# A change to a kernel

A Trainium2 kernel in Tile for eight cores. Each change is traced through the code before it is run; then its result is given, and at the end why.

## The inputs

From the reference program:

~~~python
kernel_name = 'mk_seq_preln_d1_jaxref_r4_24ad5a'
_drawn_inputs = setup_float32
def setup_float32(seed: int=0):
    np.random.seed(seed)
    _w = jnp.asarray
    def _L0_attn_setup():
        import jax, jax.numpy as jnp
        import numpy as np
        import math
        DIM = 256
        NUM_HEADS = 16
        HEAD_DIM = DIM // NUM_HEADS
        MAX_BIAS = 8.0
        SCALE = HEAD_DIM ** (-0.5)
        def _alibi_slopes(n):
            def pow2(n):
                start = 2.0 ** (-2.0 ** (-(math.log2(n) - 3)))
                return [start * start ** i for i in range(n)]
            if math.log2(n).is_integer():
                return pow2(n)
            c = 2 ** math.floor(math.log2(n))
            return pow2(c) + _alibi_slopes(2 * c)[0::2][:n - c]
        def _rotate_half(t):
            t1, t2 = jnp.split(t, 2, axis=-1)
            return jnp.concatenate([-t2, t1], axis=-1)
        key = jax.random.key(0)
        k1, k2, k3, k4 = jax.random.split(key, 4)
        B, N, C = (2, 512, DIM)
        x = jax.random.normal(k1, (B, N, C), dtype=jnp.float32)
        qkv_w = jax.random.normal(k2, (3 * C, C), dtype=jnp.float32) * C ** (-0.5)
        proj_w = jax.random.normal(k3, (C, C), dtype=jnp.float32) * C ** (-0.5)
        proj_b = jax.random.normal(k4, (C,), dtype=jnp.float32) * 0.01
        slopes = jnp.asarray(np.array(_alibi_slopes(NUM_HEADS), dtype=np.float32))
        return {'x': x, 'qkv_w': qkv_w, 'proj_w': proj_w, 'proj_b': proj_b, 'slopes': slopes}
    _L0_attn_in = _L0_attn_setup()
    def _L0_ffn_setup():
        import jax, jax.numpy as jnp
        import numpy as np
        key = jax.random.key(0)
        k1, k2, k3, k4, k5 = jax.random.split(key, 5)
        d_in, d_out, r = (256, 256, 32)
        x = jax.random.normal(k1, (8, 2048, d_in), dtype=jnp.float32)
        W = jax.random.normal(k2, (d_out, d_in), dtype=jnp.float32) * (1.0 / np.sqrt(d_in))
        b = jax.random.normal(k3, (d_out,), dtype=jnp.float32) * 0.01
        V_r = jax.random.normal(k4, (d_in, r), dtype=jnp.float32) * (1.0 / np.sqrt(d_in))
        C = jax.random.normal(k5, (d_out, r), dtype=jnp.float32) * (1.0 / np.sqrt(r))
        return {'x': x, 'W': W, 'b': b, 'V_r': V_r, 'C': C}
    _L0_ffn_in = _L0_ffn_setup()
    _d = {'L0_attn_x': _L0_attn_in['x'], 'L0_attn_qkv_w': _L0_attn_in['qkv_w'], 'L0_attn_proj_w': _L0_attn_in['proj_w'], 'L0_attn_proj_b': _L0_attn_in['proj_b'], 'L0_attn_slopes': _L0_attn_in['slopes'], 'L0_ffn_W': _L0_ffn_in['W'], 'L0_ffn_b': _L0_ffn_in['b'], 'L0_ffn_V_r': _L0_ffn_in['V_r'], 'L0_ffn_C': _L0_ffn_in['C']}
    _x0 = _d['L0_attn_x']
    _d['L0_attn_x'] = jax.random.normal(jax.random.fold_in(jax.random.key(0), 1), (32, 512, 256), dtype=_x0.dtype)
    del _x0
    return _d
def setup_float32(seed=0):
    import zlib
    import numpy as np
    out = dict(_drawn_inputs(seed))
    spreads = {}
    factors = {'L0_attn_proj_b': 6.307, 'L0_ffn_b': 8.0}
    for name, (base, spread) in spreads.items():
        noise = np.random.default_rng([zlib.crc32(name.encode()), seed]).standard_normal(out[name].shape)
        drawn = base * np.exp(spread * noise) if base else spread * noise
        out[name] = jnp.asarray(drawn.astype(out[name].dtype))
    for name, factor in factors.items():
        out[name] = (out[name] * factor).astype(out[name].dtype)
    return out
def setup_inputs():
    return {k: jnp.asarray(v).astype(jnp.bfloat16) for k, v in setup_float32(0).items()}
~~~

## The kernel

This version passes the check below.

~~~python
import numpy as np
import ml_dtypes
from contextlib import ExitStack
import concourse.bass as bass
import concourse.tile as tile
from concourse import mybir
F32 = mybir.dt.float32
BF16 = mybir.dt.bfloat16
ALU = mybir.AluOpType
ACTF = mybir.ActivationFunctionType
ET = mybir.EngineType
NB = 4
H = 16
D = 16
C = 256
S = 512
NBLK = 4
G = 4
P = 128
RING = 48
EPS = 1e-5
NU = NB * G * 16
STEPS = []
while sum(STEPS) < NU:
    STEPS.append(min(3 - len(STEPS) % 2, NU - sum(STEPS)))
NT = len(STEPS)
SHIFT = 6.0
DIAG = 66.0
RC_MIN = 1e-35
RC_MAX = 1e4
G_MAX = 19.0
N_OK = NB * G * NBLK * 4 + G
FORCE_SLOW = False
PARTS = [(0, 2), (2, 1), (3, 1)]
def input_shard_spec():
    return {"L0_attn_x": (("core_a", "core_b", "hbm"), None, None)}
def _trig_table():
    inv_freq = 1.0 / 10000.0 ** (np.arange(0, D, 2, dtype=np.float32) / D)
    freqs = np.arange(S, dtype=np.float32)[:, None] * inv_freq[None, :].astype(np.float32)
    cos = np.tile(np.cos(freqs), (1, 2))
    sin = np.sin(freqs)
    trig = np.concatenate([cos, -sin, sin], axis=1).astype(np.float32)
    trig = trig.reshape(NBLK, P, 32).transpose(1, 0, 2).reshape(P, -1)
    k = np.arange(P, dtype=np.float32)
    m = np.minimum(k[:, None] - k[None, :], 0.0)
    return np.ascontiguousarray(np.concatenate([trig, m], axis=1).astype(np.float32))
def _feature_table():
    tok = np.arange(S)
    qb = tok // P
    rel = (tok % P).astype(np.float32)
    f = np.zeros((S, 2, 32), np.float32)
    for kb in range(3):
        after = (qb > kb).astype(np.float32)
        here = (qb == kb).astype(np.float32)
        f[:, 0, 16 + kb] = -after
        f[:, 1, 16 + kb] = here * (P - rel)
        f[:, 0, 19 + kb] = -after * rel
        f[:, 1, 19 + kb] = here
        f[:, 0, 22 + kb] = -after * P * (qb - kb - 1)
        f[:, 1, 22 + kb] = here
    for kb in range(4):
        here = (qb == kb).astype(np.float32)
        f[:, 0, 25 + kb] = here
        f[:, 1, 25 + kb] = -4.0 * DIAG * here
    f[:, 0, 29] = 1.0
    f[:, 1, 29] = -4.0 * SHIFT
    t = np.broadcast_to(f.reshape(NBLK, P, 2, 1, 32), (NBLK, P, 2, 4, 32))
    t = t.transpose(1, 0, 2, 3, 4).reshape(P, -1)
    return np.ascontiguousarray(t).astype(ml_dtypes.bfloat16)
def kernel(tc: tile.TileContext, ins: dict, outs: list) -> None:
    nc = tc.nc
    with ExitStack() as es:
        _build(tc, nc, ins, outs[0], es)
def _build(tc, nc, ins, out_d, es):
    x_d = ins["L0_attn_x"]
    groups = [list(range(8))]
    cpool = es.enter_context(tc.tile_pool(name="const", bufs=1))
    xpool = es.enter_context(tc.tile_pool(name="xp", bufs=3))
    wpool = es.enter_context(tc.tile_pool(name="work", bufs=2))
    spool = es.enter_context(tc.tile_pool(name="spsum", bufs=1, space=bass.MemoryType.PSUM))
    mpool = es.enter_context(tc.tile_pool(name="mpsum", bufs=3, space=bass.MemoryType.PSUM))
    ident_d = nc.inline_tensor(np.eye(P, dtype=np.float32).astype(ml_dtypes.bfloat16), name="ident_c")
    mask_d = nc.inline_tensor(np.kron(np.eye(8), np.ones((16, 16))).astype(ml_dtypes.bfloat16), name="mask_c")
    trig_d = nc.inline_tensor(_trig_table(), name="trig_c")
    feat_d = nc.inline_tensor(_feature_table(), name="feat_c")
    x_t = {}
    def load_x(b):
        x_t[b] = xpool.tile([P, NBLK, C], BF16, name="x_t")
        nc.sync.dma_start(out=x_t[b][:], in_=x_d[b].rearrange("(k p) c -> p k c", p=P))
    load_x(0)
    ident = cpool.tile([P, P], BF16, name="ident")
    nc.scalar.dma_start(out=ident[:], in_=ident_d[:])
    wq_nat = cpool.tile([P, 6, C], BF16, name="wq_nat")
    wq_v = ins["L0_attn_qkv_w"].rearrange("(j p) c -> p j c", p=P)
    nc.scalar.dma_start(out=wq_nat[:], in_=wq_v)
    trig = cpool.tile([P, NBLK * 32 + P], F32, name="trig")
    nc.sync.dma_start(out=trig[:], in_=trig_d[:])
    sl = cpool.tile([P, H], BF16, name="sl")
    nc.sync.dma_start(out=sl[:], in_=ins["L0_attn_slopes"][:].partition_broadcast(P))
    qk_tok = []
    for g in range(G):
        t = cpool.tile([P, NBLK, 2, 4, 32], BF16, name=f"qk_tok{g}")
        nc.sync.dma_start(out=t[:].rearrange("p a b c d -> p (a b c d)"), in_=feat_d[:])
        qk_tok.append(t)
    pw_nat = cpool.tile([P, 2, C], BF16, name="pw_nat")
    nc.sync.dma_start(out=pw_nat[:], in_=ins["L0_attn_proj_w"].rearrange("(j p) c -> p j c", p=P))
    fw_nat = cpool.tile([P, 2, C], BF16, name="fw_nat")
    nc.sync.dma_start(out=fw_nat[:], in_=ins["L0_ffn_W"].rearrange("(j p) c -> p j c", p=P))
    vc_nat = cpool.tile([P, 2, 2, 32], BF16, name="vc_nat")
    nc.sync.dma_start(out=vc_nat[:, 0], in_=ins["L0_ffn_V_r"].rearrange("(j p) r -> p j r", p=P))
    nc.sync.dma_start(out=vc_nat[:, 1], in_=ins["L0_ffn_C"].rearrange("(j p) r -> p j r", p=P))
    hmask = cpool.tile([P, P], BF16, name="hmask")
    nc.sync.dma_start(out=hmask[:], in_=mask_d[:])
    brow = cpool.tile([P, 2, 2, C], BF16, name="brow")
    one0 = cpool.tile([P, P], BF16, name="one0")
    ones = cpool.tile([P, 1], BF16, name="ones")
    nc.gpsimd.memset(ones[:], 1.0)
    neghalf = cpool.tile([P, NBLK], F32, name="neghalf")
    nc.gpsimd.memset(neghalf[:], -0.5)
    v_aug = [cpool.tile([P, NBLK, H, 32], BF16, name=f"v_aug{i}") for i in range(2)]
    p_ring = cpool.tile([P, RING, S], BF16, name="p_ring")
    e_t = cpool.tile([P, H, P], BF16, name="e_t")
    a_t = cpool.tile([P, H], F32, name="a_t")
    a4 = cpool.tile([P, H], BF16, name="a4")
    wT = cpool.tile([P, 2, 3 * C], BF16, name="wT")
    pT = cpool.tile([P, 2, C], BF16, name="pT")
    fT = cpool.tile([P, 2, C], BF16, name="fT")
    warm = cpool.tile([P, 1], F32, name="warm")
    diag_c = cpool.tile([P, 1], F32, name="diag_c")
    nc.gpsimd.memset(diag_c[:], DIAG)
    rc_all = cpool.tile([P, NB, G, NBLK, 4], F32, name="rc_all")
    cnt = cpool.tile([P, 3], F32, name="cnt")
    tv = trig[:, 0 : NBLK * 32].rearrange("p (k t) -> p k t", k=NBLK)
    mtab = trig[:, NBLK * 32 : NBLK * 32 + P]
    def bank_bf(w=1024):
        return mpool.tile([P, w], BF16, name="ps_bf", tag="m")
    def bank_f():
        return mpool.tile([P, 512], F32, name="ps_f", tag="m")
    lnt = {}
    def ln_st(key, src, k):
        if key not in lnt:
            n = src.shape[1]
            st = wpool.tile([P, n, 6], F32, name=f"st{n}")
            mv = wpool.tile([P, n, 2], F32, name=f"mv{n}")
            ve = wpool.tile([P, n], F32, name=f"ve{n}")
            rs = wpool.tile([P, n], F32, name=f"rs{n}")
            lnt[key] = (st, mv, ve, rs)
        nc.vector.bn_stats(out=lnt[key][0][:, k, :], in_=src[:, k, :])
    def ln_ag(key):
        st, mv, ve, rs = lnt[key]
        n = st.shape[1]
        for k in range(n):
            nc.vector.bn_aggr(out=mv[:, k, :], in_=st[:, k, :])
        nc.vector.tensor_scalar(out=ve[:], in0=mv[:, :, 1], scalar1=EPS, scalar2=None, op0=ALU.add)
    def ln_pow(key):
        st, mv, ve, rs = lnt[key]
        nc.gpsimd.tensor_tensor(out=rs[:], in0=ve[:], in1=neghalf[:, 0 : st.shape[1]], op=ALU.pow)
    def ln_nm(key, src, dst, k):
        st, mv, ve, rs = lnt[key]
        nc.vector.tensor_scalar(out=dst[:, k, :], in0=src[:, k, :], scalar1=mv[:, k, 0:1],
                                scalar2=rs[:, k : k + 1], op0=ALU.subtract, op1=ALU.mult)
    def ln_all(key, src, dst):
        n = src.shape[1]
        for k in range(n):
            ln_st(key, src, k)
        ln_ag(key)
        ln_pow(key)
        for k in range(n):
            ln_nm(key, src, dst, k)
    def transpose_tok(src, dst):
        n = src.shape[1]
        ps = bank_bf()
        for k in range(n):
            for cc in range(2):
                o = (cc * n + k) * P
                nc.tensor.transpose(ps[:, o : o + P], src[:, k, cc * P : (cc + 1) * P], ident[:])
        nc.vector.tensor_copy(dst[:], ps[:, 0 : 2 * n * P].rearrange("p (a b) -> p a b", a=2))
    xn_t, xT, qkT, o_tok = {}, {}, {}, {}
    def A1_norm(b, k):
        if k == 0:
            xn_t[b] = wpool.tile([P, NBLK, C], BF16, name="xn")
        ln_nm(("x", b), x_t[b], xn_t[b], k)
    def A2(b):
        xT[b] = wpool.tile([P, 2, S], BF16, name="xT")
        transpose_tok(xn_t.pop(b), xT[b])
    def A3(b, g):
        ps = bank_f()
        for k in range(NBLK):
            for cc in range(2):
                nc.tensor.matmul(ps[:, k * P : (k + 1) * P], lhsT=xT[b][:, cc, k * P : (k + 1) * P],
                                 rhs=wT[:, cc, g * P : (g + 1) * P], start=cc == 0, stop=cc == 1)
        pv = ps[:].rearrange("p (k h d) -> p k h d", k=NBLK, d=D)
        t1 = wpool.tile([P, NBLK, 8, D], BF16, name="t1")
        t2 = wpool.tile([P, NBLK, 8, D], BF16, name="t2")
        nc.vector.tensor_tensor(out=t1[:], in0=pv, in1=tv[:, :, 0:16].unsqueeze(2).to_broadcast([P, NBLK, 8, D]),
                                op=ALU.mult)
        nc.vector.tensor_tensor(out=t2[:, :, :, 0:8], in0=pv[:, :, :, 8:16],
                                in1=tv[:, :, 16:24].unsqueeze(2).to_broadcast([P, NBLK, 8, 8]), op=ALU.mult)
        nc.vector.tensor_tensor(out=t2[:, :, :, 8:16], in0=pv[:, :, :, 0:8],
                                in1=tv[:, :, 24:32].unsqueeze(2).to_broadcast([P, NBLK, 8, 8]), op=ALU.mult)
        nc.vector.tensor_tensor(out=qk_tok[g][:].rearrange("p k w r e -> p k (w r) e")[:, :, :, 0:16],
                                in0=t1[:], in1=t2[:], op=ALU.add)
    def A4(b, half):
        ps = bank_f()
        for kk in range(2):
            k = half * 2 + kk
            for cc in range(2):
                nc.tensor.matmul(ps[:, kk * C : (kk + 1) * C], lhsT=xT[b][:, cc, k * P : (k + 1) * P],
                                 rhs=wT[:, cc, 512:768], start=cc == 0, stop=cc == 1)
        nc.vector.tensor_copy(v_aug[b % 2][:, half * 2 : half * 2 + 2, :, 0:16],
                              ps[:].rearrange("p (k h d) -> p k h d", k=2, d=D))
    def A5(b, g):
        ps = bank_bf()
        for w in range(2):
            for k in range(NBLK):
                o = w * S + k * P
                nc.tensor.transpose(ps[:, o : o + P], qk_tok[g][:, k, w].rearrange("p r e -> p (r e)"), ident[:])
        qkT[b, g] = wpool.tile([P, 2, S], BF16, name="qkT", bufs=8)
        nc.vector.tensor_copy(qkT[b, g][:], ps[:].rearrange("p (a b) -> p a b", a=2))
    units = []
    where = {}
    for b in range(NB):
        if b < NB - 1:
            for g in range(G):
                for kb in range(NBLK):
                    for r in range(4):
                        for qb in range(NBLK):
                            where[b, g, r, kb, qb] = (len(units), qb * P)
                        units.append((b, g, r, [(kb, 0, S)]))
        else:
            for q0, qn in PARTS:
                kn = 4 // qn
                for g in range(G):
                    first = (q0 // kn) * kn
                    for k0 in [first] + [k for k in range(0, NBLK, kn) if k != first]:
                        kbs = [q0] + [k for k in range(k0, k0 + kn) if k != q0] if qn == 1 else range(k0, k0 + kn)
                        for r in range(4):
                            segs = []
                            for i, kb in enumerate(kbs):
                                for q in range(qn):
                                    where[b, g, r, kb, q0 + q] = (len(units), (i * qn + q) * P)
                                segs.append((kb, q0 * P, qn * P))
                            units.append((b, g, r, segs))
    def qk_triple(t):
        u0 = sum(STEPS[:t])
        n = STEPS[t]
        ps = spool.tile([P, 3 - t % 2, S], F32, name=f"ps_s{3 - t % 2}")
        nseg = max(len(units[u0 + i][3]) for i in range(n))
        for j in range(nseg):
            for i in range(n):
                b, g, r, segs = units[u0 + i]
                if j >= len(segs):
                    continue
                kt = qkT[b, g]
                kb, q0, qn = segs[j]
                nc.tensor.matmul(ps[:, i, j * qn : (j + 1) * qn],
                                 lhsT=kt[32 * r : 32 * r + 32, 1, kb * P : (kb + 1) * P],
                                 rhs=kt[32 * r : 32 * r + 32, 0, q0 : q0 + qn], start=True, stop=True)
        s0 = u0 % RING
        m = min(n, RING - s0)
        nc.scalar.activation(out=p_ring[:, s0 : s0 + m, :], in_=ps[:, 0:m, :], func=ACTF.Exp, scale=0.25)
        if m < n:
            nc.scalar.activation(out=p_ring[:, 0 : n - m, :], in_=ps[:, m:n, :], func=ACTF.Exp, scale=0.25)
    def diag(u):
        b, g, r, segs = units[u]
        s = u % RING
        ev = e_t[:, 4 * g : 4 * g + 4, :]
        offs = []
        o = 0
        for kb, q0, qn in segs:
            if q0 <= kb * P < q0 + qn:
                offs.append(o + kb * P - q0)
            o += qn
        for o in offs:
            blk = p_ring[:, s : s + 4, o : o + P]
            nc.gpsimd.tensor_tensor(out=blk, in0=blk, in1=ev, op=ALU.mult)
    avb = {}
    def AV(b, g, qbs, key):
        if key not in avb:
            avb[key] = mpool.tile([P, NBLK, 4, 32], F32, name="ps_o", tag="m")
        ps = avb[key]
        for qb in qbs:
            for r in range(4):
                for kb in range(NBLK):
                    u, o = where[b, g, r, kb, qb]
                    nc.tensor.matmul(ps[:, qb, r, :], lhsT=p_ring[:, u % RING, o : o + P],
                                     rhs=v_aug[b % 2][:, kb, 4 * g + r, :], start=kb == 0, stop=kb == NBLK - 1)
    def AVn(b, g, q0, qn, key):
        ps = avb.pop(key)
        rc = rc_all[:, b, g, q0 : q0 + qn, :]
        nc.vector.reciprocal(rc, ps[:, q0 : q0 + qn, :, 16])
        ot = o_tok[b, q0]
        nc.vector.tensor_tensor(
            out=ot[:, :, 64 * g : 64 * g + 64].rearrange("p k (r d) -> p k r d", d=D),
            in0=ps[:, q0 : q0 + qn, :, 0:16], in1=rc.unsqueeze(3).to_broadcast([P, qn, 4, D]), op=ALU.mult)
    oT, y_t, hn_t, hT, mine = {}, {}, {}, {}, {}
    def C_ot(b, q0, qn):
        oT[b, q0] = wpool.tile([P, 2, qn * P], BF16, name=f"oT{qn}", bufs=1 if qn == 2 else 2)
        transpose_tok(o_tok.pop((b, q0)), oT[b, q0])
    def proj_half(src, wt, bias, res, dst, dst0, kn):
        ps = bank_f()
        nc.tensor.matmul(ps[:, 0 : kn * C], lhsT=one0[:], rhs=brow[:, bias, 0:kn, :].rearrange("p k c -> p (k c)"),
                         start=True, stop=False)
        for kk in range(kn):
            k = dst0 + kk
            o = kk * C
            for cc in range(2):
                nc.tensor.matmul(ps[:, o : o + C], lhsT=src[:, cc, k * P : (k + 1) * P], rhs=wt[:, cc, :],
                                 start=False, stop=kk == kn - 1 and cc == 1)
        nc.vector.tensor_tensor(out=dst[:, dst0 : dst0 + kn, :],
                                in0=ps[:, 0 : kn * C].rearrange("p (k c) -> p k c", k=kn), in1=res, op=ALU.add)
    def C_proj(b, q0, qn, half):
        if half == 0:
            y_t[b, q0] = wpool.tile([P, qn, C], F32, name=f"y{qn}", bufs=1 if qn == 2 else 2)
        kn = min(2, qn)
        proj_half(oT[b, q0], pT, 0, x_t[b][:, q0 + 2 * half : q0 + 2 * half + kn, :], y_t[b, q0], 2 * half, kn)
    def C_norm(b, q0, qn, k):
        if k == 0:
            hn_t[b, q0] = wpool.tile([P, qn, C], BF16, name=f"hn{qn}", bufs=1 if qn == 2 else 2)
        ln_nm(("y", b, q0), y_t[b, q0], hn_t[b, q0], k)
    def C_ht(b, q0, qn):
        hT[b, q0] = wpool.tile([P, 2, qn * P], BF16, name=f"hT{qn}", bufs=1 if qn == 2 else 2)
        transpose_tok(hn_t.pop((b, q0)), hT[b, q0])
    def C_ffn(b, q0, qn, half, extra=0):
        if half == 0:
            mine[b, q0] = wpool.tile([P, qn * C + extra], BF16, name=f"mine{qn}", bufs=1 if qn == 2 else 2)
        kn = min(2, qn)
        proj_half(hT[b, q0], fT, 1, y_t[b, q0][:, 2 * half : 2 * half + kn, :],
                  mine[b, q0][:, 0 : qn * C].rearrange("p (k c) -> p k c", c=C), 2 * half, kn)
    def C_send(b, q0, qn, extra=0):
        ev = wpool.tile([P, 8, qn * C + extra], BF16, name=f"ev{qn}", bufs=1 if qn > 1 else 2)
        with tc.collective(replica_groups=groups, shared_outs=[ev[:]], sems=1) as cc_:
            (recv,) = cc_.sems
            inc = cc_.remote_dma_broadcast_einops(ev[:], mine[b, q0][:], remote_sem=recv, repeat="R p f -> S p R f")
            cc_.wait_inc(recv, inc, acquire=[ev[:]])
        for r in range(8):
            nc.sync.dma_start(out=out_d[r * NB + b, q0 * P : (q0 + qn) * P].rearrange("(k p) c -> p k c", p=P),
                              in_=ev[:, r, 0 : qn * C].rearrange("p (k c) -> p k c", c=C))
        return ev
    CHK0 = (NB - 1) * G * NBLK * 4
    def chk(rc, col):
        n = rc.free_size()
        m1 = wpool.tile([P, n], F32, name=f"m1_{n}", bufs=1)
        m2 = wpool.tile([P, n], F32, name=f"m2_{n}", bufs=1)
        nc.vector.tensor_scalar(out=m1[:], in0=rc, scalar1=RC_MAX, scalar2=None, op0=ALU.is_le)
        nc.vector.scalar_tensor_tensor(out=m2[:], in0=rc, scalar=RC_MIN, in1=m1[:], op0=ALU.is_ge, op1=ALU.mult,
                                       accum_out=cnt[:, col : col + 1])
    def chk_early():
        chk(rc_all[:, 0 : NB - 1].rearrange("p b g k r -> p (b g k r)"), 0)
        nc.vector.tensor_tensor(out=cnt[:, 0:1], in0=cnt[:, 0:1], in1=cnt[:, 2:3], op=ALU.add)
    def chk_rows():
        chk(rc_all[:, NB - 1].rearrange("p g k r -> p (g k r)"), 1)
    def chk_put():
        nc.vector.tensor_scalar(out=mine[3, 3][:, C : C + 16], in0=cnt[:, 0:1].to_broadcast([P, 16]), scalar1=cnt[:, 1:2],
                                scalar2=float(N_OK), op0=ALU.add, op1=ALU.not_equal)
    gm = cpool.tile([P, 2, G, P], BF16, name="gm")
    def g1():
        ps = bank_f()
        for g in range(G):
            for cc in range(2):
                w = wT[:, cc, g * P : (g + 1) * P]
                nc.tensor.matmul(ps[:, g * P : (g + 1) * P], lhsT=w, rhs=w, start=cc == 0, stop=cc == 1)
        nc.vector.tensor_tensor(out=gm[:, 0], in0=ps[:].rearrange("p (g e) -> p g e", g=G),
                                in1=hmask[:].unsqueeze(1).to_broadcast([P, G, P]), op=ALU.mult)
    def g_sq():
        ps = bank_f()
        for g in range(G):
            nc.tensor.matmul(ps[:, g * P : (g + 1) * P], lhsT=gm[:, 0, g], rhs=gm[:, 0, g], start=True, stop=True)
        nc.vector.tensor_copy(gm[:, 1], ps[:].rearrange("p (g e) -> p g e", g=G))
    def g_chk():
        ps = bank_f()
        for g in range(G):
            nc.tensor.matmul(ps[:, g * P : (g + 1) * P], lhsT=gm[:, 1, g], rhs=gm[:, 1, g], start=True, stop=True)
        gs = wpool.tile([P, G], F32, name="gs")
        nc.vector.tensor_reduce(out=gs[:], in_=ps[:].rearrange("p (g e) -> p g e", g=G), op=ALU.add,
                                axis=mybir.AxisListType.X, apply_absolute_value=True)
        gc = wpool.tile([P, G], F32, name="gc")
        nc.vector.tensor_scalar(out=gc[:], in0=gs[:], scalar1=G_MAX, scalar2=None, op0=ALU.is_le)
        nc.vector.reduce_sum(cnt[:, 2:3], gc[:], axis=mybir.AxisListType.X)
    def flag_of(ev):
        tot = wpool.tile([P, 1], F32, name="tot")
        totb = wpool.tile([P, 1], BF16, name="totb")
        nc.vector.reduce_sum(tot[:], ev[:, :, C], axis=mybir.AxisListType.X)
        nc.vector.tensor_scalar(out=totb[:], in0=tot[:], scalar1=0.0, scalar2=None,
                                op0=ALU.not_equal)
        ps = bank_f()
        nc.tensor.matmul(ps[0:1, 0:1], lhsT=totb[:], rhs=ones[:], start=True, stop=True)
        fl = wpool.tile([1, 1], mybir.dt.int32, name="fl")
        nc.vector.tensor_scalar(out=fl[:], in0=ps[0:1, 0:1], scalar1=-1.0 if FORCE_SLOW else 0.5, scalar2=None,
                                op0=ALU.is_ge)
        return fl
    def slow_path():
        mb = wpool.tile([P, P], BF16, name="mb", bufs=1)
        mN = wpool.tile([P, P], F32, name="mN", bufs=1)
        a32 = wpool.tile([P, H], F32, name="a32", bufs=1)
        nc.vector.tensor_copy(mb[:], mtab)
        nc.vector.tensor_scalar(out=a32[:], in0=sl[:], scalar1=32.0, scalar2=None, op0=ALU.mult)
        ps = bank_bf()
        nc.tensor.transpose(ps[:, 0:P], mb[:], ident[:])
        nc.vector.tensor_copy(mN[:], ps[:, 0:P])
        for b in range(NB):
            load_x(b)
            lnt.clear()
            xn_t[b] = wpool.tile([P, NBLK, C], BF16, name="xn")
            ln_all(("x", b), x_t[b], xn_t[b])
            A2(b)
            A4(b, 0)
            A4(b, 1)
            o_tok[b, 0] = wpool.tile([P, NBLK, C], BF16, name="o_tok4")
            for g in range(G):
                A3(b, g)
                A5(b, g)
                kt = qkT[b, g]
                po = bank_f()
                pov = po[:].rearrange("p (k r e) -> p k r e", k=NBLK, r=4)
                for qb in range(NBLK):
                    for r in range(4):
                        h = 4 * g + r
                        sp = spool.tile([P, 3, S], F32, name="ps_s3")
                        nc.tensor.matmul(sp[:, 0, :], lhsT=kt[32 * r : 32 * r + 32, 0, qb * P : (qb + 1) * P],
                                         rhs=kt[32 * r : 32 * r + 32, 1, :], start=True, stop=True)
                        ss = wpool.tile([P, S], F32, name="ss", bufs=1)
                        nc.vector.tensor_copy(ss[:], sp[:, 0, :])
                        dg = slice(qb * P, (qb + 1) * P)
                        nc.vector.scalar_tensor_tensor(out=ss[:, dg], in0=mN[:], scalar=a32[:, h : h + 1],
                                                       in1=ss[:, dg], op0=ALU.mult, op1=ALU.add)
                        nc.vector.tensor_scalar(out=ss[:, dg], in0=ss[:, dg], scalar1=4.0 * DIAG, scalar2=None,
                                                op0=ALU.add)
                        mx = wpool.tile([P, 1], F32, name="mx")
                        nc.vector.reduce_max(mx[:], ss[:], axis=mybir.AxisListType.X)
                        nc.vector.tensor_scalar(out=mx[:], in0=mx[:], scalar1=-0.25, scalar2=None, op0=ALU.mult)
                        pr = wpool.tile([P, S], BF16, name="pr", bufs=1)
                        nc.scalar.activation(out=pr[:], in_=ss[:], func=ACTF.Exp, scale=0.25, bias=mx[:])
                        pt = bank_bf()
                        for kb in range(NBLK):
                            nc.tensor.transpose(pt[:, kb * P : (kb + 1) * P], pr[:, kb * P : (kb + 1) * P], ident[:])
                        prT = wpool.tile([P, S], BF16, name="prT", bufs=1)
                        nc.vector.tensor_copy(prT[:], pt[:, 0:S])
                        for kb in range(NBLK):
                            nc.tensor.matmul(pov[:, qb, r, :], lhsT=prT[:, kb * P : (kb + 1) * P],
                                             rhs=v_aug[b % 2][:, kb, h, :], start=kb == 0, stop=kb == NBLK - 1)
                avb[b, g] = pov
                AVn(b, g, 0, NBLK, (b, g))
            C_ot(b, 0, 4)
            C_proj(b, 0, 4, 0)
            C_proj(b, 0, 4, 1)
            hn_t[b, 0] = wpool.tile([P, NBLK, C], BF16, name="hn4")
            ln_all(("y", b, 0), y_t[b, 0], hn_t[b, 0])
            C_ht(b, 0, 4)
            C_ffn(b, 0, 4, 0)
            C_ffn(b, 0, 4, 1)
            C_send(b, 0, 4)
    def w_qkv(cc):
        ps = bank_bf()
        for j in range(6):
            nc.tensor.transpose(ps[:, j * P : (j + 1) * P], wq_nat[:, j, cc * P : (cc + 1) * P], ident[:])
        eng = nc.vector.tensor_copy if cc == 0 else nc.scalar.copy
        wv = wT[:, cc, 0:512].rearrange("p (g w e) -> p w g e", g=G, w=2)
        eng(wv, ps[:, 0:512].rearrange("p (w g e) -> p w g e", w=2, g=G))
        eng(wT[:, cc, 512:768], ps[:, 512:768])
    def w_proj():
        ps = bank_bf()
        for cc in range(2):
            for j in range(2):
                o = cc * C + j * P
                nc.tensor.transpose(ps[:, o : o + P], pw_nat[:, j, cc * P : (cc + 1) * P], ident[:])
        nc.vector.tensor_copy(pT[:], ps[:, 0:512].rearrange("p (a b) -> p a b", a=2))
    vcT = cpool.tile([32, 2, C], BF16, name="vcT")
    def w_vc():
        ps = bank_bf()
        for w in range(2):
            for j in range(2):
                o = w * C + j * P
                nc.tensor.transpose(ps[0:32, o : o + P], vc_nat[:, w, j, :], ident[:])
        nc.vector.tensor_copy(vcT[:], ps[0:32, 0:512].rearrange("p (a b) -> p a b", a=2))
    def w_ffn():
        ps = bank_f()
        for cc in range(2):
            for j in range(2):
                o = cc * C + j * P
                nc.tensor.matmul(ps[:, o : o + P], lhsT=fw_nat[:, j, cc * P : (cc + 1) * P], rhs=ident[:],
                                 start=True, stop=False)
                nc.tensor.matmul(ps[:, o : o + P], lhsT=vcT[:, 0, cc * P : (cc + 1) * P],
                                 rhs=vcT[:, 1, j * P : (j + 1) * P], start=False, stop=True)
        nc.vector.tensor_copy(fT[:], ps[:].rearrange("p (a b) -> p a b", a=2))
    def feat_scale(g, eng):
        av = a4[:, 4 * g : 4 * g + 4].unsqueeze(1).unsqueeze(3)
        tq = qk_tok[g][:, :, 0, :, 16:19]
        tk = qk_tok[g][:, :, 1, :, 19:25]
        eng.tensor_tensor(out=tq, in0=tq, in1=av.to_broadcast([P, NBLK, 4, 3]), op=ALU.mult)
        eng.tensor_tensor(out=tk, in0=tk, in1=av.to_broadcast([P, NBLK, 4, 6]), op=ALU.mult)
    with tc.manual_schedule(engines={ET.PE, ET.DVE, ET.Pool, ET.Activation}):
        nc.vector.memset(warm[:], 0.0)
        nc.scalar.activation(out=warm[:], in_=warm[:], func=ACTF.Exp)
        for k in range(NBLK):
            ln_st(("x", 0), x_t[0], k)
        ln_ag(("x", 0))
        ln_pow(("x", 0))
        w_qkv(0)
        w_qkv(1)
        nc.vector.tensor_scalar(out=a_t[:], in0=sl[:], scalar1=8.0, scalar2=None, op0=ALU.mult)
        nc.vector.tensor_scalar(out=a4[:], in0=sl[:], scalar1=32.0, scalar2=None, op0=ALU.mult)
        feat_scale(0, nc.gpsimd)
        for i in range(2):
            nc.gpsimd.memset(v_aug[i][:], 0.0)
            nc.gpsimd.memset(v_aug[i][:, :, :, 16:17], 1.0)
            feat_scale(i + 1, nc.gpsimd)
        feat_scale(3, nc.gpsimd)
        nc.gpsimd.memset(brow[:], 0.0)
        nc.gpsimd.memset(one0[:], 0.0)
        nc.gpsimd.memset(one0[0:1, :], 1.0)
        for kk in range(2):
            nc.sync.dma_start(out=brow[0:1, 0, kk, :], in_=ins["L0_attn_proj_b"][:].unsqueeze(0))
            nc.sync.dma_start(out=brow[0:1, 1, kk, :], in_=ins["L0_ffn_b"][:].unsqueeze(0))
        for k in range(NBLK):
            A1_norm(0, k)
        A2(0)
        A3(0, 0)
        for h in range(H):
            nc.scalar.activation(out=e_t[:, h, :], in_=mtab, func=ACTF.Exp, scale=a_t[:, h : h + 1],
                                 bias=diag_c[:])
        A5(0, 0)
        for b in range(1, 3):
            load_x(b)
        def new_o(b, q0, qn):
            o_tok[b, q0] = wpool.tile([P, qn, C], BF16, name=f"o_tok{qn}", bufs=1 if qn == 2 else 2)
        pieces = {}
        def add(key, fn, args=(), pe=0, dve=0, pool=0, deps=(), bank=None, dl=0.0, rel=0, emit_deps=()):
            pieces[key] = dict(key=key, fn=fn, args=args, pe=pe, dve=dve, pool=pool, deps=list(deps), bank=bank,
                               dl=dl, rel=rel, edeps=list(emit_deps))
        def first_unit(b, g):
            return b * 64 + (g * 16 if b < NB - 1 else g * 4 * PARTS[0][1])
        def last_unit(b, g):
            return b * 64 + (g * 16 + 15 if b < NB - 1 else 48 + g * 4 + 3)
        gap = 64 / 3
        order = [(b, g) for b in range(NB) for g in range(G)]
        qidx = {bg: i for i, bg in enumerate(order)}
        for b in range(NB):
            t0 = b * gap
            if b > 0:
                if b == 3:
                    add(("ld", 3), load_x, (3,), dl=t0 - 20, rel=(b - 1) * 64)
                for k in range(NBLK):
                    add(("xst", b, k), ln_st, (("x", b), x_t.get(b), k), dve=335, dl=t0 - 16,
                        deps=[("ld", 3)] if b == 3 else [], rel=(b - 1) * 64 - 8)
                add(("xag", b), ln_ag, (("x", b),), dve=450, dl=t0 - 15, deps=[("xst", b, k) for k in range(NBLK)])
                add(("xpw", b), ln_pow, (("x", b),), pool=700, dl=t0 - 15, deps=[("xag", b)])
                for k in range(NBLK):
                    add(("xnm", b, k), A1_norm, (b, k), dve=280, dl=t0 - 14, deps=[("xpw", b)])
                add(("A2", b), A2, (b,), pe=530, dve=600, dl=t0 - 12, bank="t", deps=[("xnm", b, k) for k in range(NBLK)])
            for h in range(2):
                add(("A4", b, h), A4, (b, h), pe=530, dve=600, bank="t", dl=t0 + 5 if b == 0 else t0 - 1,
                    deps=[("A2", b)] if b else [], emit_deps=[("AVn", b - 2, G - 1)] if b >= 2 else [])
            for g in range(G):
                if (b, g) == (0, 0):
                    continue
                u = first_unit(b, g)
                add(("A3", b, g), A3, (b, g), pe=530, dve=1620, bank="t", dl=u / 3 - 8,
                    deps=[("A2", b)] if b else [], emit_deps=[("A5", b - 1, g)] if b and (b - 1, g) != (0, 0) else [])
                i = qidx[b, g]
                rel = 0
                if i >= 8:
                    rel = last_unit(*order[i - 8]) + 1
                add(("A5", b, g), A5, (b, g), pe=530, dve=600, bank="t", dl=u / 3 - 6, deps=[("A3", b, g)], rel=rel)
            halves = [(0, NBLK)] if b < NB - 1 else PARTS
            for q0, qn in halves:
                fin = []
                for g in range(G):
                    if b < NB - 1:
                        units_ = [b * 64 + g * 16 + 4 * j for j in range(4)]
                    else:
                        units_ = [b * 64 + q0 * 16 + g * 4 * qn]
                    for u in units_:
                        add(("dg", u), diag, (u,), pool=1150 if b < NB - 1 else 1150 * qn, dl=u / 3, rel=u + 4)
                    key = (b, g, q0)
                    lu = b * 64 + (g * 16 + 15 if b < NB - 1 else (q0 + 0) * 16 + (g + 1) * 4 * qn - 1)
                    dl = lu / 3 + 6
                    for qb in range(q0, q0 + qn):
                        dep = [("dg", u) for u in units_] + [("A4", b, 0), ("A4", b, 1)]
                        if qb > q0:
                            dep.append(("AV", b, g, qb - 1))
                        add(("AV", b, g, qb), AV, (b, g, (qb,), key), pe=410, deps=dep, rel=lu + 1, dl=dl,
                            bank="o" if qb == q0 else "u")
                    dep = [("AV", b, g, qb) for qb in range(q0, q0 + qn)]
                    if g == 0:
                        add(("no", b, q0), new_o, (b, q0, qn), deps=dep, dl=dl)
                    dep.append(("no", b, q0))
                    add(("AVn", b, g) if b < NB - 1 else ("AVn", b, g, q0), AVn, (b, g, q0, qn, key), dve=620, deps=dep,
                        dl=dl, bank="f")
                    fin.append(("AVn", b, g) if b < NB - 1 else ("AVn", b, g, q0))
                if (b, q0) == (NB - 1, PARTS[-1][0]):
                    continue
                d0 = lu / 3 + 6
                nh = (qn + 1) // 2
                kn = min(qn, 2)
                add(("ot", b, q0), C_ot, (b, q0, qn), pe=132 * qn, dve=150 * qn, bank="t", dl=d0, deps=fin)
                for h in range(nh):
                    add(("pj", b, q0, h), C_proj, (b, q0, qn, h), pe=380 * kn, dve=301 * kn, bank="t", dl=d0 + 2,
                        deps=[("ot", b, q0)] + ([("pj", b, q0, h - 1)] if h else []))
                    for k in range(kn):
                        add(("yst", b, q0, 2 * h + k), lambda kk, b=b, q0=q0: ln_st(("y", b, q0), y_t[b, q0], kk),
                            (2 * h + k,), dve=335, dl=d0 + 3, deps=[("pj", b, q0, h)])
                add(("yag", b, q0), ln_ag, (("y", b, q0),), dve=75 * qn + 150, dl=d0 + 4,
                    deps=[("yst", b, q0, k) for k in range(qn)])
                add(("ypw", b, q0), ln_pow, (("y", b, q0),), pool=700, dl=d0 + 4, deps=[("yag", b, q0)])
                for k in range(qn):
                    add(("ynm", b, q0, k), C_norm, (b, q0, qn, k), dve=323, dl=d0 + 5, deps=[("ypw", b, q0)])
                add(("ht", b, q0), C_ht, (b, q0, qn), pe=132 * qn, dve=150 * qn, bank="t", dl=d0 + 6,
                    deps=[("ynm", b, q0, k) for k in range(qn)])
                for h in range(nh):
                    add(("ff", b, q0, h), C_ffn, (b, q0, qn, h), pe=380 * kn, dve=301 * kn, bank="t", dl=d0 + 8,
                        deps=[("ht", b, q0)] + ([("ff", b, q0, h - 1)] if h else []))
                add(("sd", b, q0), C_send, (b, q0, qn), dl=d0 + 9, deps=[("ff", b, q0, h) for h in range(nh)])
        add(("wp",), w_proj, pe=265, dve=300, bank="t", dl=20)
        add(("wv",), w_vc, pe=265, dve=300, bank="t", dl=21)
        add(("wf",), w_ffn, pe=530, dve=600, bank="t", dl=22, deps=[("wv",)])
        add(("g1",), g1, pe=530, dve=600, bank="t", dl=50, rel=90)
        add(("g2",), g_sq, pe=265, dve=600, bank="t", dl=52, deps=[("g1",)])
        add(("g3",), g_chk, pe=265, dve=800, bank="t", dl=54, deps=[("g2",)])
        add(("ce",), chk_early, dve=700, dl=75, deps=[("g3",), ("AVn", 2, 3)])
        pieces[("pj", 0, 0, 0)]["deps"].append(("wp",))
        pieces[("ff", 0, 0, 0)]["deps"].append(("wf",))
        done = {}
        act_end = {-1: 0.0, -2: 0.0}
        u_start = [sum(STEPS[:i]) for i in range(NT + 1)]
        step_of = [i for i in range(NT) for _ in range(STEPS[i])]
        exp_of = lambda u: act_end[step_of[u]]
        pe = dve = pool = 0.0
        banks = [0.0, 0.0, 0.0]
        nalloc = 0
        own = {}
        n = 0
        LAT = 200.0
        def ready_at(p):
            r = 0.0
            for d in p["edeps"]:
                if d not in done:
                    return None
            for d in p["deps"]:
                if d not in done:
                    return None
                r = max(r, done[d])
            if p["rel"] > 0:
                if p["rel"] > u_start[n]:
                    return None
                r = max(r, exp_of(min(p["rel"], NU) - 1) + 100)
            return r
        def ring_ok(n):
            for u in range(u_start[n], u_start[n + 1]):
                if u >= RING:
                    b, g, r, segs = units[u - RING]
                    qb = segs[0][1] // P
                    k = ("AVn", b, g) if b < NB - 1 else ("AVn", b, g, qb)
                    if k not in done:
                        return False
            return True
        def qkt_ready(n):
            r = 0.0
            for u in range(u_start[n], u_start[n + 1]):
                b, g = units[u][0], units[u][1]
                if (b, g) == (0, 0):
                    continue
                if ("A5", b, g) not in done:
                    return None
                r = max(r, done["A5", b, g])
            return r
        guard = 0
        while pieces or n < NT:
            guard += 1
            assert guard < 20000, (n, list(pieces)[:20])
            events = []
            cand = []
            for p in pieces.values():
                if p["pool"]:
                    r = ready_at(p)
                    if r is not None:
                        cand.append((r, p["dl"], p))
            cand = [c for c in cand if c[0] <= pe]
            if cand:
                cand.sort(key=lambda c: (c[2]["key"][0] == "dg", c[0]))
                r, _, p = cand[0]
                p["fn"](*p["args"])
                pool = max(pool, r) + p["pool"]
                done[p["key"]] = pool + LAT
                del pieces[p["key"]]
                continue
            qk_possible = False
            if n < NT and ring_ok(n):
                q = qkt_ready(n)
                if q is not None:
                    qk_possible = True
                    q = max(q, act_end[n - 2] + 150)
                    if q <= pe + 30:
                        qk_triple(n)
                        pe = max(pe, q) + 390
                        act_end[n] = max(act_end[n - 1] + 20, pe + LAT) + 51 + 427 * STEPS[n]
                        n += 1
                        continue
                    events.append(q)
            limit = 1e18
            if n < NT:
                limit = max(act_end[n - 1] - LAT - 390, act_end[n - 2] + 150)
            best = None
            for p in pieces.values():
                if p["pool"]:
                    continue
                r = ready_at(p)
                if r is None:
                    continue
                if p["pe"]:
                    if p["bank"] in ("t", "o"):
                        r = max(r, banks[nalloc % 3])
                    if r > pe + 30:
                        events.append(r)
                        continue
                    late = pe + p["pe"] > limit + 100
                    if late and qk_possible:
                        events.append(limit + 1)
                        continue
                    rank = (late, p["dl"])
                elif p["dve"]:
                    r = max(r, dve - 100)
                    if r > pe + 30:
                        events.append(r)
                        continue
                    rank = (False, p["dl"] - 3)
                else:
                    if r > pe + 30:
                        events.append(r)
                        continue
                    rank = (False, -1.0)
                if best is None or rank < best[0]:
                    best = (rank, p)
            if best is not None:
                p = best[1]
                p["fn"](*p["args"])
                if p["key"] == ("ld", 3):
                    for k in range(NBLK):
                        pieces["xst", 3, k]["args"] = (("x", 3), x_t[3], k)
                f = pe
                if p["pe"]:
                    pe += p["pe"]
                    f = pe + LAT
                if p["dve"]:
                    dve = max(dve, f) + p["dve"]
                    f = dve + LAT
                if p["key"][0] == "ld":
                    f += 3000
                done[p["key"]] = f
                if p["bank"] == "t":
                    banks[nalloc % 3] = f
                    nalloc += 1
                elif p["bank"] == "o":
                    held = nalloc % 3
                    banks[held] = 1e15
                    nalloc += 1
                    own[p["key"][1], p["key"][2]] = held
                elif p["bank"] == "f":
                    banks[own.pop((p["key"][1], p["key"][2]))] = f
                del pieces[p["key"]]
                continue
            for p in pieces.values():
                if p["pool"]:
                    r = ready_at(p)
                    if r is not None:
                        events.append(r)
            events = [e for e in events if e > pe]
            assert events, (n, pe, list(pieces)[:30])
            pe = min(events)
        chk_rows()
        C_ot(3, 3, 1)
        C_proj(3, 3, 1, 0)
        hn_t[3, 3] = wpool.tile([P, 1, C], BF16, name="hn1")
        ln_all(("y", 3, 3), y_t[3, 3], hn_t[3, 3])
        C_ht(3, 3, 1)
        C_ffn(3, 3, 1, 0, 16)
        chk_put()
        evl = C_send(3, 3, 1, 16)
        fl = flag_of(evl)
    bad = nc.values_load(fl[0:1, 0:1], min_val=0, max_val=1)
    with tc.If(bad > 0):
        slow_path()
~~~

## The check

Each version is built for the chip and then run in the instruction-level simulator with its race detector on. The run must end, and the outputs must be finite and agree with the reference within bounds. A version can fail by a data race, a semaphore race, a deadlock, NaN or inf, wrong values, a read of memory that it has not written, or a refusal by the build. The simulator fills memory that was never written with NaN and refuses most reads of bytes that still belong to an earlier tile. Tile gives a tile its slot at its first write; tiles of one tag take their slots in the order in which the code first writes them, while other ready work may be reordered; a deadlock over slots is found when the kernel is built. The race detector takes semaphore waits and drains, with what follows from them, as order. Queue order serves between TensorE's matmuls and transposes, except in the row-tile case below; on another engine it does not order a compute instruction's write after an earlier compute instruction's read, whatever the distance. It also counts as data races, when nothing orders them, two engines on one PSUM bank and 32-partition quadrant, reads included; two matmuls from different row tiles of one tiling mode into one bank and quadrant; and two Pool instructions in which different Q7 cores both read or both write the same 16 partitions, the cores being counted from each operand's start partition. A wait on an engine's compute instruction covers its earlier compute instructions. Most reads of SBUF or PSUM bytes last written under another tensor's name are refused, padding included.

## Change 1, to the kernel above

~~~diff
--- before.py
+++ after.py
@@ -78,7 +78,7 @@
     xpool = es.enter_context(tc.tile_pool(name="xp", bufs=3))
     wpool = es.enter_context(tc.tile_pool(name="work", bufs=2))
     spool = es.enter_context(tc.tile_pool(name="spsum", bufs=1, space=bass.MemoryType.PSUM))
-    mpool = es.enter_context(tc.tile_pool(name="mpsum", bufs=3, space=bass.MemoryType.PSUM))
+    mpool = es.enter_context(tc.tile_pool(name="mpsum", bufs=1, space=bass.MemoryType.PSUM))
     ident_d = nc.inline_tensor(np.eye(P, dtype=np.float32).astype(ml_dtypes.bfloat16), name="ident_c")
     mask_d = nc.inline_tensor(np.kron(np.eye(8), np.ones((16, 16))).astype(ml_dtypes.bfloat16), name="mask_c")
     trig_d = nc.inline_tensor(_trig_table(), name="trig_c")
@@ -132,10 +132,17 @@
     cnt = cpool.tile([P, 3], F32, name="cnt")
     tv = trig[:, 0 : NBLK * 32].rearrange("p (k t) -> p k t", k=NBLK)
     mtab = trig[:, NBLK * 32 : NBLK * 32 + P]
+    pick = {"next": None, "rr": 0, "mod": 3}
+    def mtag():
+        i = pick["next"]
+        if i is None:
+            i = pick["rr"]
+            pick["rr"] = (i + 1) % pick["mod"]
+        return f"m{i}"
     def bank_bf(w=1024):
-        return mpool.tile([P, w], BF16, name="ps_bf", tag="m")
+        return mpool.tile([P, w], BF16, name="ps_bf", tag=mtag())
     def bank_f():
-        return mpool.tile([P, 512], F32, name="ps_f", tag="m")
+        return mpool.tile([P, 512], F32, name="ps_f", tag=mtag())
     lnt = {}
     def ln_st(key, src, k):
         if key not in lnt:
@@ -277,7 +284,7 @@
     avb = {}
     def AV(b, g, qbs, key):
         if key not in avb:
-            avb[key] = mpool.tile([P, NBLK, 4, 32], F32, name="ps_o", tag="m")
+            avb[key] = mpool.tile([P, NBLK, 4, 32], F32, name="ps_o", tag=mtag())
         ps = avb[key]
         for qb in qbs:
             for r in range(4):
@@ -390,6 +397,7 @@
                                 op0=ALU.is_ge)
         return fl
     def slow_path():
+        pick.update(next=None, rr=0, mod=2)
         mb = wpool.tile([P, P], BF16, name="mb", bufs=1)
         mN = wpool.tile([P, P], F32, name="mN", bufs=1)
         a32 = wpool.tile([P, H], F32, name="a32", bufs=1)
@@ -411,7 +419,9 @@
                 A3(b, g)
                 A5(b, g)
                 kt = qkT[b, g]
+                pick["next"] = 2
                 po = bank_f()
+                pick["next"] = None
                 pov = po[:].rearrange("p (k r e) -> p k r e", k=NBLK, r=4)
                 for qb in range(NBLK):
                     for r in range(4):
@@ -627,7 +637,6 @@
         exp_of = lambda u: act_end[step_of[u]]
         pe = dve = pool = 0.0
         banks = [0.0, 0.0, 0.0]
-        nalloc = 0
         own = {}
         n = 0
         LAT = 200.0
@@ -709,7 +718,7 @@
                     continue
                 if p["pe"]:
                     if p["bank"] in ("t", "o"):
-                        r = max(r, banks[nalloc % 3])
+                        r = max(r, min(banks))
                     if r > pe + 30:
                         events.append(r)
                         continue
@@ -733,6 +742,8 @@
                     best = (rank, p)
             if best is not None:
                 p = best[1]
+                held = banks.index(min(banks))
+                pick["next"] = held
                 p["fn"](*p["args"])
                 if p["key"] == ("ld", 3):
                     for k in range(NBLK):
@@ -748,12 +759,9 @@
                     f += 3000
                 done[p["key"]] = f
                 if p["bank"] == "t":
-                    banks[nalloc % 3] = f
-                    nalloc += 1
+                    banks[held] = f
                 elif p["bank"] == "o":
-                    held = nalloc % 3
                     banks[held] = 1e15
-                    nalloc += 1
                     own[p["key"][1], p["key"][2]] = held
                 elif p["bank"] == "f":
                     banks[own.pop((p["key"][1], p["key"][2]))] = f
@@ -767,6 +775,7 @@
             events = [e for e in events if e > pe]
             assert events, (n, pe, list(pieces)[:30])
             pe = min(events)
+        pick["next"] = None
         chk_rows()
         C_ot(3, 3, 1)
         C_proj(3, 3, 1, 0)
~~~

### Trace

1. The hunks in order.
 - `mpool` goes from `bufs=3` to `bufs=1`.
 - `pick`/`mtag()` are added; `bank_bf` and `bank_f` take tags m0, m1, m2 in place of "m".
 - `AV` takes `mtag()` for `ps_o`.
 - `slow_path` resets `pick` to `mod=2`; `po` is pinned to m2.
 - `nalloc` goes.
 - A bank piece is now gated by `min(banks)`.
 - The chosen index `held` is put in `pick["next"]` before `p["fn"]`.
 - The bookkeeping writes `banks[held]`.
 - `pick["next"] = None` follows the loop.

2. PSUM space. `ps_s3` is [P,3,512] F32, three banks; `ps_s2` takes two. m0, m1, m2 with one slot each take three. The total is 8 banks of 2 KiB, exactly the PSUM of the Trainium skill's page on it. `ps_bf` is 1024×2 B, `ps_f` 512×4 B and `ps_o` 4·4·32·4 B: each is 2048 B, so no two live tiles share a bank.

3. Prologue. `next` is None and `mod` is 3. `w_qkv(0)` takes m0, `w_qkv(1)` m1, `A2(0)` m2, `A3(0,0)` m0, `A5(0,0)` m1. Each function writes the tile and issues its reader (`tensor_copy`, `nc.scalar.copy`, or the `tensor_tensor` ops of `A3`) before returning. When `A3(0,0)` writes m0, the vector copies of `w_qkv(0)` are already in the code. `rr` ends at 2.

4. Loop, one allocation per piece? The pieces with `bank="t"` are A2, A3, A4, A5, C_ot, C_proj, C_ht, C_ffn, w_proj, w_vc, w_ffn, g1, g_sq, g_chk. Each calls one of `bank_bf`/`bank_f` exactly once, through `transpose_tok` or `proj_half` in some cases. So the bank modelled and the tag used are the same index.

5. Does a piece without a bank allocate under a stale or wrong `next`? `pick["next"] = held` is set for every piece of the second branch, but ln_st, ln_ag, A1_norm, C_norm, new_o, load_x, chk_early and C_send never call `mtag()`. The Pool branch runs `diag` and `ln_pow` only; `qk_triple` uses `spool`. `AV` with `bank="u"` (qb > q0) depends on the previous qb, so `key` is already in `avb`. The stale value is never read.

6. Held tile. For AV(0,0,0): with banks [0,0,0], or whatever minimum stands then, `held` is its index, `avb[key]` gets that tag, `banks[held] = 1e15`, and `own[0,0] = held`. AV qb=1,2,3 write the same tile. `AVn` reads it twice and then `banks[own.pop(...)] = f`. Until then `min(banks)` picks another index, so no tile under that tag is written in code before `AVn`.

7. What if all three are held? Then `min(banks)` is 1e15 and every "t"/"o" piece fails `r > pe + 30`. Progress needs the remaining AV pieces and AVn. An AV "u" depends only on the previous AV and on `dg` and `A4`, which AV qb==q0 already required; AVn depends on AV and `new_o`. None needs a bank. A late AV only pushes `limit + 1` as an event, and once the ring blocks, `qk_possible` is False. So `pe = min(events)` does not reach 1e15 while AVn is pending.

8. `own` has no q0 in its key: could (3,g,0) and (3,g,2) overlap, as several o tiles may be open? For g=3, the first part ends at unit 223 and the second's AV needs rel 240: 16 units, about 6.8 µs at 427 ns. AVn for q0=0 has the lower deadline and needs no bank. `AV(3,g,3)` likewise has rel 16 units later. An overwritten `own` would call for a very long delay in the vector model, which nothing printed suggests.

9. The emission order moves, so slot users in `wpool` need a look. qkT (8 slots) is guarded by `rel = last_unit(*order[i - 8]) + 1`. qk_tok has the emit dependency on A5(b-1,g), v_aug the one on AVn(b-2,3). xT has two slots: A2(2) follows xst with rel 56; by then unit 55 is issued, hence A5(0,3) and A3(0,3), and `ring_ok` for unit 48 demanded AVn(0,0), hence A4(0). A2(3) has rel 120: A5(1,3) is out, and AVn(1,0) for unit 112 brings A4(1). These are hard guards, not timing.

10. The softer ones: st4/mv4/ve4/rs4 (two slots) are taken in an order like x1, x2, y0, x3, y1, y2. x3's start at rel 120 takes x2's slot, whose norm pieces have deadlines near unit 85 to 92; y1 after unit 127 takes y0's, used up soon after unit 70. `load_x(3)` at rel 128 needs C_proj(0), deadline 29 (about unit 87). Choosing the earliest free bank removes stalls of the round robin, so these pieces tend to move earlier. No reversal shows.

11. Cross-engine order on reuse. A2 on m1 followed by A3 on m1: the PE write to the second tile waits for the first tile's release, which covers the vector reads. With one slot per tag that is the same kind of wait as a slot of "m", so a write against a read in one bank is ordered. The PSUM page's `first_mm` rule concerns groups open together; AV's groups are issued one complete kb chain after another in one bank, so none is open when the next starts.

12. Tail. `next` is None and `rr` 2: C_ot m2, C_proj m0, C_ht m1, C_ffn m2, `flag_of` m0. `pieces` is empty, so every AVn has been issued and no tag is held. `chk_rows` allocates no bank.

13. Slow path. `rr=0, mod=2`: the first transpose takes m0, then A2 m1, A4 m0 and m1, A3 m0, A5 m1. `po` takes m2 and `next` returns to None. The sixteen `pt` alternate m0/m1 and each is read by the copy to `prT` before the second-next `pt`. Next g: AVn has read `po` before the new `po` is written. C_ot onwards uses m0/m1. Could a rotation hit m2? `(i + 1) % pick["mod"]` never gives 2. In code order every tag's earlier tile has all its accessors before the next first write, so no cycle over slots arises.

14. Leftover names: `nalloc` was read only in the replaced lines; `held` is set before each use; the nested `mtag` mutates a dictionary, so no binding is missing.

15. Weighing: the riskiest new access is a write to a bank whose `ps_o` still awaits AVn; `banks[held] = 1e15`, with `held` also driving the tag, closes it. What remains is the altered host schedule and its soft slot orders of step 10. The forecast is a pass.

Verdict before the run: it passes the check (chance of passing: 88 in 100).

### Result

The version passed the check.

## Why change 1 passed

A near version deadlocked:

~~~text
concourse.bass_interp.DeadlockException: Deadlock detected!
Tile x_t_8014 (needed by I-8015, InstDMACopy from kernel.py::89) is waiting for a slot of tag 'x_t' (without tag= or offset=, a tile's tag is its name) of pool 'xp' (bufs=3); all of that tag's slots are held by x_t_3055, x_t_4708, x_t_6361.
Tile ps_bf_3182 (needed by I-3183, InstMatmult from kernel.py::443) is waiting for a slot of tag 'm1' of pool 'mpsum' (bufs=1); all of that tag's slots are held by ps_f_3126.
[cut]
~~~

From that version to this one:

~~~diff
--- before.py
+++ after.py
@@ -133,10 +133,10 @@
     tv = trig[:, 0 : NBLK * 32].rearrange("p (k t) -> p k t", k=NBLK)
     mtab = trig[:, NBLK * 32 : NBLK * 32 + P]
-    pick = {"next": None, "rr": 0}
+    pick = {"next": None, "rr": 0, "mod": 3}
     def mtag():
         i = pick["next"]
         if i is None:
             i = pick["rr"]
-            pick["rr"] = (i + 1) % 3
+            pick["rr"] = (i + 1) % pick["mod"]
         return f"m{i}"
     def bank_bf(w=1024):
@@ -398,4 +398,5 @@
         return fl
     def slow_path():
+        pick.update(next=None, rr=0, mod=2)
         mb = wpool.tile([P, P], BF16, name="mb", bufs=1)
         mN = wpool.tile([P, P], F32, name="mN", bufs=1)
@@ -419,5 +420,7 @@
                 A5(b, g)
                 kt = qkT[b, g]
+                pick["next"] = 2
                 po = bank_f()
+                pick["next"] = None
                 pov = po[:].rearrange("p (k r e) -> p k r e", k=NBLK, r=4)
                 for qb in range(NBLK):
~~~

The weakest place is `slow_path`, which is built inside `tc.If` whatever the flag's value. There `po` is first written after the first of sixteen `pt` tiles and stays open over the other fifteen. The version holds because `pick["next"] = 2` gives `po` tag m2, and `pick.update(next=None, rr=0, mod=2)` keeps every other `mpool` tile of the path on m0 and m1.

The near version lacked those lines. After the tail `rr` is 1, so the path's tiles are: first transpose m1, A2 m2, A4 m0 and m1, A3 m2, A5 m0, `po` m1. The `pt` tiles then take m2, m0, m1. The third needs the only slot of m1, and `po` is released only after matmuls that come later. The message agrees: `ps_bf_3182` waits for m1, held by `ps_f_3126`. The x_t line is likely a consequence: three loads of the path hold the slots and the fourth waits.

The rule, from the message and the language's slot rule: with one slot per tag, a tile waits for that exact slot. In the kernel before the change `tag="m"` with `bufs=3` let `pt` use whichever slot was free. In the main loop, `held` drives both `banks` and the tag.

On a chip. No chip run of this version is shown, and a pass in the simulator leaves that open.

The trace in hindsight. The forecast was right. Step 13 decided it: `po` on m2, rotation confined to m0/m1. Step 15 ranked the `ps_o` bookkeeping as riskier; the near run points to `po`.

Step 7 is false in "None needs a bank": `new_o` depends on the g=0 AVs, whose first has bank "o", so an AVn of g>0 does indirectly.

Step 10 is false in "x3's start at rel 120": its statistics depend on `("ld", 3)`, whose rel is 128. "used up soon after unit 70" is unsupported: y0's norm deadline is 27+5=32, unit 96, still before 128. Step 9 is false in "A2(3) has rel 120" for the same reason: `A2` has no rel of its own, and its `xst` pieces wait for `("ld", 3)` at 128. The guards that the step names hold there as well.

Steps 8 and 10 rested on timing guesses; the completed build settles those host-schedule doubts for this version.

To carry over. When one PSUM tag with several slots is split into single-slot tags, list for each long-lived tile every tile first written after its first write and before its last use, in conditional paths too, and check that none gets its tag.
